# A change to a kernel

A Trainium2 kernel in raw Bass. Each change is traced through the code before it is run; then its result is given, and at the end why.

## The inputs

From the reference program:

~~~python
kernel_name = 'mk_metaformer_d2_conv_nhwc256_8b7306'
~~~

The reference program's inputs, by name, type and shape:

~~~text
x: float32 [8, 32, 32, 256]
L0_conv_Wq: float32 [256, 256]
L0_conv_Wk: float32 [256, 256]
L0_conv_Wv: float32 [256, 256]
L0_conv_Wo: float32 [256, 256]
L0_conv_ln_g: float32 [32]
L0_conv_ln_b: float32 [32]
L0_ffn_W_gat: float32 [256, 16]
L0_ffn_att_src: float32 [4, 4]
L0_ffn_att_dst: float32 [4, 4]
L0_ffn_b_gat: float32 [16]
L0_ffn_ln_gamma: float32 [16]
L0_ffn_ln_beta: float32 [16]
L0_ffn_W1: float32 [4, 256, 512]
L0_ffn_b1: float32 [4, 512]
L0_ffn_W2: float32 [4, 512, 256]
L0_ffn_b2: float32 [4, 256]
L0_ffn_edge_index: int32 [2, 1048576]
L1_conv_rhs: float32 [3, 3, 256, 256]
L1_ffn_W_gat: float32 [256, 16]
L1_ffn_att_src: float32 [4, 4]
L1_ffn_att_dst: float32 [4, 4]
L1_ffn_b_gat: float32 [16]
L1_ffn_ln_gamma: float32 [16]
L1_ffn_ln_beta: float32 [16]
L1_ffn_W1: float32 [4, 256, 512]
L1_ffn_b1: float32 [4, 512]
L1_ffn_W2: float32 [4, 512, 256]
L1_ffn_b2: float32 [4, 256]
L1_ffn_edge_index: int32 [2, 1048576]
~~~

## The kernel

This version passes the check below. Parts that the changes do not touch are left out, as marked.

~~~python
import numpy as np
import concourse.bass as bass
from concourse import mybir
from concourse.alu_op_type import AluOpType as ALU
from contextlib import ExitStack
F32 = mybir.dt.float32
BF16, F16 = mybir.dt.bfloat16, mybir.dt.float16
I32 = mybir.dt.int32
U32 = mybir.dt.uint32
ACT = mybir.ActivationFunctionType
AX = mybir.AxisListType
B, N1, N2, C = 8, 32, 32, 256
L = N1 * N2
M = B * L
P = 128
TPB = L // P
NT = M // P
KK = C // P
H, KD = 8, C // 8
# ... lines 20 to 78 left out
def attention_layer(nc, x_in, x_out, w, qcos_t, qsin_t, cos_t, sin_t, decay_t, ln_g, ln_b, ident_in, blk_in, sel_in):
    with ExitStack() as ctx:
        def sb(name, shape, dt=F32):
            return ctx.enter_context(nc.sbuf_tensor("at_" + name, shape, dt))
        semaphores = Semaphores(nc, ctx)
        def sem(name):
            return semaphores.new("at_" + name)
# ... lines 86 to 91 left out
        ident = sb("ident", [P, P])
# ... lines 93 to 101 left out
        xnT = sb("xnT", [P, KK, L])
# ... lines 103 to 123 left out
        s_ident, s_wt, s_rot_t, s_small, s_cst, s_cen, s_csum = (
            sem(k) for k in ("ident", "wt", "rot_t", "small", "cst", "cen", "csum"))
        s_decay = [sem("decay0"), sem("decay1")]
        s_ring = [sem(f"ring{i}") for i in range(3)]
        s_x, s_xr, s_out, s_turn, s_go, s_go_p = (sem(k) for k in ("x", "xr", "out", "turn", "go", "go_p"))
        s_st, s_ag, s_ve, s_rstd, s_xn, s_tr = (sem(k) for k in ("st", "ag", "ve", "rstd", "xn", "tr"))
        s_proj, s_rot, s_vps, s_vc = (sem(k) for k in ("proj", "rot", "vps", "vc"))
        s_sc, s_a, s_av, s_den, s_sum, s_pow = (sem(k) for k in ("sc", "a", "av", "den", "sum", "pow"))
        s_o, s_dn, s_sqr, s_pq, s_var, s_rsd, s_bc, s_g, s_op = (
            sem(k) for k in ("o", "dn", "sqr", "pq", "var", "rsd", "bc", "g", "op"))
# ... lines 134 to 151 left out
        def _(sp):
# ... lines 153 to 173 left out
            sp.dma_start(ident[:, :], ident_in).then_inc(s_ident, 16)
# ... lines 175 to 249 left out
        def _(act):
            def turn(b, it=None):
# ... lines 252 to 260 left out
                def take_output(u):
# ... lines 262 to 265 left out
                    act.activation(o[:, hq, HALF * qn:HALF * qn + HALF], ps_av[:, :], ACT.Copy).then_inc(s_o, 1)
                def take_v(i):
                    act.wait_ge(s_vps, at(2, 2 + i + 1))
                    bank = ps[slot("v", i)][:, :, :].rearrange("p a l -> p (a l)").rearrange("p (t c) -> p t c", c=C)
                    act.activation(v[:, 4 * i:4 * i + 4, 0:P], bank[:, :, 0:P], ACT.Copy)
                    if main:
                        act.wait_ge(s_vc, at(1, 1))
                    act.activation(vs[:, 4 * i:4 * i + 4, :], bank[:, :, P:C], ACT.Copy).then_inc(s_ring[slot("v", i)], 1)
# ... lines 274 to 286 left out
                for u in range(NQ):
# ... lines 288 to 298 left out
                    if head and u - 1 in TRANS:
                        i = TRANS[u - 1]
                        act.wait_ge(s_tr, at(2, 2 + i + 1))
                        act.activation(xnT[:, :, HALF * i:HALF * i + HALF], ps[slot("tr", i)][:, :, :],
                                       ACT.Copy).then_inc(s_ring[slot("tr", i)], 1)
# ... lines 304 to 422 left out
        def _(pe):
            def turn(b, it=None):
                at, slot, free, drained, main, head, tail = counting(b, it)
                def scores(u):
# ... lines 427 to 429 left out
                    for p in range(2):
                        n = 2 * u + p
                        pe.wait_ge(s_ring[slot("s", n)], free("s", n))
                        for jj in range(2):
                            rows = slice(KD * (2 * p + jj), KD * (2 * p + jj) + KD)
                            ins = pe.matmul(ps[slot("s", n)][:, jj, :], kr[rows, hq, P * kb:P * kb + P],
                                            qr[rows, hq, HALF * qn:HALF * qn + HALF], start=True, stop=True,
                                            tile_position=(KD * (2 * p + jj), 0), skip_group_check=True)
                        ins.then_inc(s_sc, 1)
                def outputs(u, back=0):
# ... lines 440 to 449 left out
                    for j in range(HPQ):
                        h = HPQ * hq + j
                        ins = pe.matmul(ps_av[KD * j:KD * j + KD, :], v[:, kb, KD * h:KD * h + KD],
                                        pr[:, (2 * u + j // 2) % 4, j % 2, :], start=(kb == 0), stop=(kb == 7),
                                        tile_position=(0, KD * j), skip_group_check=True)
                    ins.then_inc(s_av, 1)
                def denominators(k, back=0):
# ... lines 457 to 460 left out
                    for j in range(HPQ):
                        ins = pe.matmul(ps_dn[KD * j:KD * j + KD, :], roots[:, :], size(2 * k, j // 2)[:, j % 2, :],
                                        start=(i == 0), stop=(i == NPAIR // NGR - 1), tile_position=(0, KD * j), skip_group_check=True)
                    ins.then_inc(s_den, 1)
                def project(what, hq, i):
                    pe.wait_ge(s_ring[slot(what, i)], free(what, i))
                    for s in range(2):
                        for k in range(KK):
                            ins = pe.matmul(ps[slot(what, i)][:, s, :], wt[:, 2 * (i // 2) + s, k, P * hq:P * hq + P],
                                            xnT[:, k, HALF * (i % 2):HALF * (i % 2) + HALF], start=(k == 0), stop=(k == KK - 1))
                    ins.then_inc(s_proj, 1)
                def values(i):
                    pe.wait_ge(s_ring[slot("v", i)], free("v", i))
                    for r in range(4):
                        t = 4 * i + r
                        for k in range(KK):
                            ins = pe.matmul(ps[slot("v", i)][:, r // 2, C * (r % 2):C * (r % 2) + C], xnT[:, k, P * t:P * t + P],
                                            wt[:, 4, k, :], start=(k == 0), stop=(k == KK - 1))
                    ins.then_inc(s_vps, 1)
                def variance(g, back=0):
                    pe.wait_ge(s_pq, at(NGR, g + 1 - NGR * back))
                    pe.wait_ge(s_ring[slot("var", g)], free("var", g))
                    pe.matmul(ps[slot("var", g)][KD * g:KD * g + KD, 0, :], blk[:, :], dn[:, :], start=True, stop=True,
                              tile_position=(0, KD * g), skip_group_check=True).then_inc(s_var, 1)
                for u in range(NQ):
# ... lines 486 to 495 left out
                    if tail and u == SPREAD:
                        pe.wait_ge(s_rsd, at(2, 0))
                        for i in range(2):
                            pe.wait_ge(s_ring[slot("bc", i)], free("bc", i))
                            for jj in range(2):
                                rows = slice(KD * (2 * jj + i), KD * (2 * jj + i) + KD)
                                ins = pe.matmul(ps[slot("bc", i)][:, jj, :], sel[rows, :], sd[rows, :], start=True, stop=True,
                                                tile_position=(KD * (2 * jj + i), 0), skip_group_check=True)
# ... lines 504 to 520 left out
                    if head and u in TRANS:
# ... lines 522 to 525 left out
                        for k in range(KK):
                            for r in range(4):
                                ins = pe.transpose(ps[slot("tr", i)][:, k, P * r:P * r + P], xn[:, 4 * i + r, P * k:P * k + P],
                                                   ident[:, :])
# ... lines 530 to 534 left out
                        project("pA", 0, PROJ_A[u])
                    if head and u in VALUES:
                        values(VALUES[u])
            pe.wait_ge(s_cst, 2)
            pe.wait_ge(s_ident, 16)
            pe.wait_ge(s_cen, 1)
            pe.wait_ge(s_small, 16 * (2 + 2 * HPQ))
            turn(-1)
            turn(0)
            with pe.Fori(0, B - 2) as it:
                turn(1, it)
            turn(B - 1)
            turn(B)
def attention_constants():
    half = (1.0 / 10000.0 ** np.linspace(0.0, 1.0, KD // 2).astype(np.float32)).astype(np.float32)
    angle = np.repeat(half, 2)
    index = (np.arange(N1)[:, None] + np.arange(N2)[None, :]).reshape(L).astype(np.float32)
    phase = (index[:, None] * angle[None, :]).astype(np.float32).astype(np.float64)
    sign = np.where(np.arange(KD) % 2 == 0, -1.0, 1.0)
    cos = np.tile(np.cos(phase).T, (HPQ, 1))
    sin = np.tile((np.sin(phase) * sign).T, (HPQ, 1))
    decay = np.log(1.0 - 2.0 ** (-2.0 - 5.0 * np.arange(H) / H))
    d1 = np.abs(np.arange(N1)[:, None] - np.arange(N1)[None, :])
    line = np.exp(d1[None] * decay[:, None, None]).sum(-1)
    total = (line[:, :, None] * line[:, None, :]).reshape(H, L)
    r = KD ** -0.5 / np.sqrt(total)
    qscale = np.repeat(r, KD, axis=0).reshape(KK, P, L).transpose(1, 0, 2)
    part = np.arange(P)
    delta = np.arange(2 * N1 - 4) - (N1 - 4)
    dist = (np.abs(delta[None, :, None] - (part // N2)[:, None, None])
            + np.abs(np.arange(N2)[None, None, :] - (part % N2)[:, None, None]))
    table = np.exp(dist[:, None] * decay[None, :, None, None]).reshape(P, H, MROW)
    head_of = np.arange(P)[:, None] // KD == np.arange(KD)[None, :] % HPQ
    spread = np.arange(P)[:, None] % KD == np.arange(P)[None, :] // KD
    return {k: np.ascontiguousarray(t.astype(np.float32)) for k, t in (
        ("qcos", cos[:, None] * qscale), ("qsin", sin[:, None] * qscale), ("cos", cos), ("sin", sin), ("decay", table),
        ("blk", head_of / KD), ("sel", spread), ("ident", np.eye(P)))}
# ... lines 572 to 577 stand in the diff
EC = NE // P
ECH = 512
HIST = 32
LSEG = 512
LROUNDS = 3
LC = EC // LSEG * 8
SEG = 256
RC = EC // SEG * 8
ROUNDS0 = 4
ROUNDS1 = 0
LATE = 1
PASSES = 6
LATE_CHUNKS = (32, 16)
CHUNKS0 = ROUNDS0 * (RC // 32)
CHUNKS1 = CHUNKS0 + len(LATE_CHUNKS)
CODE_BASE = 0x04000000
JT = 168
IDX = 12
LIST0 = 160
UNITS0 = LIST0 // IDX
RANK = 3
HALVES0 = UNITS0 * IDX // RANK
SPOTS = 4
GROUP = 12
FOUND_GROUP = 8
ABREAST = 3
MORE = 742 * IDX
MT = 512
MTT = MT // P
NBLK = M // MT
HID = 512
MB = HID // P
PAIRS = GE * NBLK
DIRECT = 8
PRE_PAIRS = PAIRS - 24
LOOPED = PAIRS - PRE_PAIRS - DIRECT
BP, BL, BD = (n // GE for n in (PRE_PAIRS, LOOPED, DIRECT))
YB = 2
PRE_NODES = (0, 0, 0, 1, 1, 1, 2, 2, 2, 2, 2, 2, 2, 2, 2, 2)
PRE_ROUND = 13
PRE_LISTS = 33
PRE_LATE = 18
PRE_UNIT = 6
IN_SCAN = 6
IN_CLAMPED = 10
IN_MERGE = 34
def ffn_layer(nc, tag, x_in, x_out, w, consts, tT, ys, hs_rows, found, more, spots):
    with ExitStack() as ctx:
        semaphores = Semaphores(nc, ctx)
        def sem(name):
            return semaphores.new(f"{tag}_s_{name}")
        def tensors(stack):
            def sb(name, shape, dt=F32):
                return stack.enter_context(nc.sbuf_tensor(f"{tag}_{name}", shape, dt))
            return sb
        sb = tensors(ctx)
        ident = sb("ident", [P, P])
        first = sb("first", [P, P])
        above = sb("above", [P, P], F16)
        not_above = sb("not_above", [P, P], F16)
        ones = sb("ones", [P, P], F16)
# ... lines 639 to 645 stand in the diff
        hs = sb("hs", [P, NT, HSW])
        ad = sb("ad", [P, NT, GH])
        state = sb("state", [P, NT, SUMW])
        gates = sb("gates", [P, NT, GE])
        count = sb("count", [P, NT])
        last = sb("last", [P, HSW])
        list0 = sb("list0", [P, LIST0], I32)
        lu = sb("lu", [P, IDX], I32)
        m8 = sb("m8", [P, 8])
        zeros = sb("zeros", [P, 16], I32)
        none = sb("none", [1, ROWW])
        tot = sb("tot", [P, 3])
        top2 = sb("top2", [P, 3])
        n_own, n_all, f1, f2 = (sb(k, [P, 1]) for k in ("n_own", "n_all", "f1", "f2"))
        most, windows, done, shift, t1, units, left = (
            sb(k, [P, 1]) for k in ("most", "windows", "done", "shift", "t1", "units", "left"))
        n_round, n_first, n_rest, n_unit, n_win, n_next = (
            sb(k, [P, 1], I32) for k in ("n_round", "n_first", "n_rest", "n_unit", "n_win", "n_next"))
        w1 = sb("w1", [P, GE, KK, HID])
        w2 = sb("w2", [P, GE, MB, C])
        b1 = sb("b1", [P, GE, MB])
        b2 = sb("b2", [P, GE, C])
        blank = sb("blank", [P, P], BF16)
        tt = sb("tt", [P, 2, KK, MT])
        hid = sb("hid", [P, 2, MB, MT])
        yst = sb("yst", [P, YB, MTT, C])
        with ExitStack() as loaded:
            sb = tensors(loaded)
            src = sb("src", [P, 2, ECH], I32)
            dst = sb("dst", [P, 2, ECH], I32)
        sb = tensors(ctx)
        bits = sb("bits", [P, JT], I32)
        pf = sb("pf", [P, LIST0])
        pb = sb("pb", [P, LIST0], BF16)
        digit = sb("digit", [P, LIST0, 2, 2], F16)
        one = sb("one", [P, 3, RANK, P], F16)
        base = sb("base", [P, P])
        slot = sb("slot", [P, LIST0])
        part_bits = sb("part_bits", [P, LIST0], I32)
        is_at = sb("is_at", [P, RANK, JT], F16)
        sent = sb("sent", [P, 2, RANK, 2 * JT], F16)
        with ExitStack() as el:
            sb = tensors(el)
            key = sb("key", [P, EC])
            fa = sb("fa", [P, ECH])
            fb = sb("fb", [P, ECH])
            ia = sb("ia", [P, ECH], I32)
            ib = sb("ib", [P, ECH], I32)
            ic = sb("ic", [P, ECH], I32)
            picked = sb("picked", [P, LROUNDS * LC])
            m128 = sb("m128", [P, LC])
            lo = sb("lo", [P, RC, 2], BF16)
            hi = sb("hi", [P, RC, 2], BF16)
            cand = sb("cand", [P, RC])
            late = sb("late", [P, LATE * RC])
            segs = sb("segs", [P, EC // SEG])
            lsegs = sb("lsegs", [P, EC // LSEG])
            zero = sb("zero", [P, P], BF16)
            nodes = ExitStack()
            sb = tensors(nodes)
            xt = sb("xt", [P, 2, MTT, C])
            xn = sb("xn", [P, 2, MTT, C])
            xnT = sb("xnT", [P, 2, KK, MT])
            stats = sb("stats", [P, MTT, 6])
            mv = sb("mv", [P, MTT, 2])
            ve = sb("ve", [P, MTT])
# ... lines 712 to 717 stand in the diff
                sb = tensors(sorted_)
                g = sb("g", [P, JT, HSW])
                raw = sb("raw", [P, JT], I32)
                order = sb("order", [P, JT], I32)
                i_src = sb("i_src", [P, JT], I32)
                cf = sb("cf", [P, JT])
                cb = sb("cb", [P, JT], BF16)
                keep = sb("keep", [P, 2, JT])
                ge = sb("ge", [P, NT + 1])
                has = sb("has", [P, NT])
                at_row = sb("at_row", [P, 2, NT])
                i_row = sb("i_row", [P, 2, 2, NT], I32)
                work = sb("work", [P, NT // 2, JT], BF16)
                slot_of = sb("slot_of", [P, 2, JT])
            nodes.close()
            with ExitStack() as hots:
                sb = tensors(hots)
                one_lo = sb("one_lo", [P, 2, HIST, P], BF16)
                one_hi = sb("one_hi", [P, 2, HIST, NT], BF16)
        with ExitStack() as em:
            sb = tensors(em)
            top = sb("top", [P, NT, GH])
            of_last = sb("of_last", [P, NT, GH])
            new = sb("new", [P, NT, GH])
            ym = sb("ym", [P, 2, NT, GH])
            ye = sb("ye", [P, 2, NT, GH])
            cz = sb("cz", [P, NT])
            sum2 = sb("sum2", [P, NT, SUMW])
            rows = sb("rows", [P, JT, ROWW])
            pay = sb("pay", [P, GF, JT])
            tail = ExitStack()
            yb = tail.enter_context(nc.sbuf_tensor(f"{tag}_yb", [P, 3, GE * MTT, C], F32))
            xo = tail.enter_context(nc.sbuf_tensor(f"{tag}_xo", [P, 3, MTT, C], F32))
            xd = tail.enter_context(nc.sbuf_tensor(f"{tag}_xd", [P, BD, MTT, C], F32))
            tail.close()
            res = sb("res", [P, NT, ROWW])
            pen = sb("pen", [P, GH, JT])
            keeps = sb("keeps", [P, GH, JT])
            own = sb("own", [P, JT, SPOTS])
            adj = sb("adj", [P, GH, JT])
            e = sb("e", [P, GH, JT])
            rm = sb("rm", [P, GH, JT])
            xm = sb("xm", [P, 2, GH, JT])
            xe = sb("xe", [P, 2, GH, JT])
        spot = pay[:, :, :].rearrange("p k j -> p (k j)").rearrange("p (k j h) -> p k j h", k=SPOTS, h=GH)
        owned = rows[:, :, :].rearrange("p j c -> p (j c)")[:, 0:SPOTS * JT * GH].rearrange("p (k j h) -> p k j h", k=SPOTS, h=GH)
        starts = xm[:, 0, :, :]
        fac = keeps
        blanks = sent[:, :, :, :].rearrange("p a c j -> p (a c j)").bitcast(F32)[:, JT * GH // 2:JT * GH // 2 + JT * GH]
        tm = new[:, :, :]
        flat_rows = rows[:, :, :].rearrange("p j c -> p (j c)")
        acc, t16 = (flat_rows[:, NT * GF * k:NT * GF * k + NT * GF].rearrange("p (t f) -> p t f", f=GF) for k in range(2))
        spare = pay[:, :, :].rearrange("p k j -> p (k j)")
        t4, s4, beats, is1, is2 = (spare[:, NT * GE * k:NT * GE * k + NT * GE].rearrange("p (t f) -> p t f", f=GE) for k in range(5))
        mean, var, rstd2, nhalf, c1, c2, best, second, v1, v2, euler = (
            spare[:, NT * GE * 5 + NT * k:NT * GE * 5 + NT * k + NT] for k in range(11))
        def bank(name):
            return ctx.enter_context(nc.psum_tensor(f"{tag}_{name}", [P, 512], F32))
        ps_u = [bank(f"pu{i}") for i in range(2)]
        ps_d = [bank(f"pd{i}") for i in range(2)]
        ps_r = [bank(f"pr{i}") for i in range(2)]
# ... lines 779 to 785 stand in the diff
        table = ps_r[1][:, 0:2 * JT]
        s_const, s_mem, s_none, s_vec, s_turn, s_go, s_pgo = (
            sem(k) for k in ("const", "mem", "none", "vec", "turn", "go", "pgo"))
        s_x, s_edges, s_tT = ([sem(f"{k}{i}") for i in range(2)] for k in ("x", "edges", "tT"))
        s_ve, s_sd, s_xn, s_tr, s_xnT, s_h, s_hsb, s_hs, s_free = (
            sem(k) for k in ("ve", "sd", "xn", "tr", "xnT", "h", "hsb", "hs", "free"))
        s_tot, s_top, s_one, s_hist, s_round, s_loop, s_own, s_all, s_nums, s_m8, s_more, s_list0 = (
# ... lines 793 to 798 stand in the diff
        s_up, s_act, s_down, s_ev, s_open, s_fill = (sem(k) for k in ("up", "act", "down", "ev", "open", "fill"))
        s_nwin, s_slots, s_src, s_rout, s_found, s_end, s_again, s_last = (
            sem(k) for k in ("nwin", "slots", "src", "rout", "found", "end", "again", "last"))
        s_e0, s_p0, s_xm, s_xe, s_ym, s_ye, s_m, s_next, s_var, s_rstd, s_dif, s_ex = (
            sem(k) for k in ("e0", "p0", "xm", "xe", "ym", "ye", "m", "next", "var", "rstd", "dif", "ex"))
        s_gat = [sem(f"gat{k}") for k in range(ABREAST)]
        s_fnd = [sem(f"fnd{k}") for k in range(ABREAST)]
        s_put = [sem(f"put{k}") for k in range(SPOTS)]
        s_blanks, s_first, s_spot = sem("blanks"), sem("first"), sem("spot")
        def landed(n, group, k):
            return 16 * group * len(range(k, n // group, ABREAST))
        s_tail = [sem(f"tail{k}") for k in range(3)]
        s_out = [sem(f"out{k}") for k in range(3)]
        s_xd, s_outd = sem("xd"), sem("outd")
        s_comb = sem("comb")
        def exchange_semaphores(k, *more_names):
            return {n: sem(f"{k}_{n}") for n in ("one", "rank", "hit", "sent", "prod") + more_names}
        xa = exchange_semaphores("a")
        xu, xb = (exchange_semaphores(k, "list", "sel") for k in ("u", "b"))
        CONSTS = 16 * 15
        LAST = "last"
        ys_v = ys.rearrange("e m c -> (e m c)").rearrange("(t p x) -> t p x", t=NBLK, p=P)
        STORED = NBLK - BD
        TAIL_ORDER = [d for i in range(DIRECT) for d in [
            ("stored", t) for t in range(-(-i * STORED // DIRECT), -(-(i + 1) * STORED // DIRECT))] + [("direct", i)]]
        edges_v = w["edges"].rearrange("a (p n) -> a p n", p=P)
        found_v = found[0:P * JT, :].rearrange("(p j) c -> p (j c)", j=JT)
        spots_v = [a[0:P * JT, :].rearrange("(p j) c -> p (j c)", j=JT) for a in spots]
        MAXWIN = NE // JT + 1
        MAXUNIT = MORE // IDX
        FIRSTS, RESTS = (LROUNDS * LC - LIST0) // 8, LSEG // 8 - LROUNDS
        block = ctx.enter_context(nc.Block())
        @block.sync
        def _(sp):
            def block_x(b):
                sp.dma_start(xt[:, b % 2, :, :], x_in[MT * b:MT * b + MT, :].rearrange("(t p) c -> p t c", p=P)).then_inc(s_x[b % 2], 16)
            def block_edges(b):
# ... lines 836 to 839 left out
            for into, from_ in ((ident, consts["ident"]), (first, consts["first"]), (above, consts["above"]), (not_above, consts["not_above"]), (places, consts["places"]), (iota, consts["iota_row"]),
                            (part, consts["part"])):
                sp.dma_start(into[:, :], from_).then_inc(s_const, 16)
            sp.dma_start(wg[:, :, 0:GF], w["w_gat"]).then_inc(s_const, 16)
            sp.dma_start(a_s[:, :], w["att_src"].to_broadcast([P, GF])).then_inc(s_const, 16)
            sp.dma_start(a_d[:, :], w["att_dst"].to_broadcast([P, GF])).then_inc(s_const, 16)
            for k, v_ in enumerate((w["b_gat"], w["ln_gamma"], w["ln_beta"])):
                sp.dma_start(vec[:, k, :], v_.to_broadcast([P, GF])).then_inc(s_const, 16)
# ... lines 848 to 928 left out
        def _(pool):
# ... lines 930 to 936 left out
            for b in range(NBLK):
                pool.wait_ge(s_hsb, b + 1)
                pool.dma_start(hs_rows[MT * b:MT * b + MT, :].rearrange("(t p) c -> p t c", p=P),
                               hs[:, MTT * b:MTT * b + MTT, :]).then_inc(s_hs, 16)
# ... lines 941 to 996 left out
        def _(pe):
# ... lines 998 to 1021 left out
            def down(k, r, c, m):
                if c == 0:
                    if r == 0:
                        wait(s_act, m, 4 * LOOPED, 4 * k + 4)
                    if r % 2 == 0:
                        wait(s_fill, m, 2 * LOOPED, 2 * k + 1 + r // 2)
                ins = pe.matmul(ps_d[r // 2][:, C * (r % 2):C * (r % 2) + C], hid[:, k % 2, c, P * r:P * r + P], w2[:, k % GE, c, :],
                                start=False, stop=(c == MB - 1), skip_group_check=True)
                if r % 2 and c == MB - 1:
                    ins.then_inc(s_down, 1)
            def fourths(n, begin, end, m=None):
                for z in range(at[0], at[0] + n):
                    k, q, part_of = begin + z // 16, z // 4 % 4, z % 4
                    if part_of < KK and k < end:
                        up(k, q, part_of, m)
                    if part_of >= KK and begin < k <= end:
                        for c in range(MB // 2):
                            down(k - 1, q, MB // 2 * (part_of - KK) + c, m)
                at[0] += n
            def experts(n, begin, end, m=None):
                fourths(4 * n, begin, end, m)
            def pre(n):
                experts(n, 0, PRE_PAIRS)
            def pre_part(n):
                fourths(n, 0, PRE_PAIRS)
            pe.wait_ge(s_mem, 1)
            pe.wait_ge(s_const, CONSTS)
            for d in ps_d:
                for c in range(4):
                    ins = pe.matmul(d[:, P * c:P * c + P], blank[:, :], blank[:, :], start=(c == 0), stop=(c == 3), skip_group_check=True)
                ins.then_inc(s_open, 1)
            def turned(b):
                pe.wait_ge(s_xn, b + 1)
                if b >= 1:
                    pe.wait_ge(s_xnT, 2 * b)
                for c in range(KK):
                    for t in range(MTT):
                        ins = pe.transpose(ps_r[c][:, P * t:P * t + P], xn[:, b % 2, t, P * c:P * c + P], ident[:, :])
# ... lines 1060 to 1078 stand in the diff
                    ins = pe.matmul(hist, one_hi[:, q % 2, j:j + 2, :].rearrange("p a b -> p (a b)"),
                                    one_lo[:, q % 2, j:j + 2, :].rearrange("p a b -> p (a b)"), start=False, stop=False,
                                    skip_group_check=True)
                ins.then_inc(s_hist, 1)
            def histogram(s_at):
                for q in range(RC // HIST):
                    chunk(q, HIST, s_at(q))
            pre(PRE_LISTS)
            def spread(a, n, width):
                return a.unsqueeze(1).to_broadcast([P, n, width])
            def empty_table():
                return pe.matmul(table.rearrange("p (k j) -> p k j", k=4), blank[:, :], spread(blank[:, 0:JT // 2], 4, JT // 2),
                                 start=True, stop=False, skip_group_check=True)
            def begin(h):
                pe.matmul(rank, above[:, :], one[:, h % 3, :, :], start=False, stop=False, skip_group_check=True)
                for c in range(RANK - 1):
                    ins = pe.matmul(rank[:, c + 1:RANK, :], ones[:, :], spread(one[:, h % 3, c, :], RANK - 1 - c, P),
                                    start=False, stop=False, skip_group_check=True)
                return ins
            def complete(h):
                pe.matmul(rank, not_above[:, :], one[:, h % 3, :, :], start=False, stop=False, skip_group_check=True)
                for c in range(1, RANK):
                    pe.matmul(rank[:, 0:c, :], ones[:, :], spread(one[:, h % 3, c, :], c, P),
                              start=False, stop=False, skip_group_check=True)
            def products(h):
                for c in range(RANK):
                    ins = pe.matmul(table, one[:, h % 3, c, :], sent[:, h % 2, c, :], start=False, stop=False, skip_group_check=True)
                return ins
            pe.matmul(rank, blank[:, :], spread(blank[:, :], RANK, P), start=True, stop=False, skip_group_check=True)
            empty_table()
            for h in range(HALVES0):
                pe.wait_ge(xa["one"], h + 1)
                begin(h).then_inc(xa["rank"], 1)
                if h >= 1:
                    pe.wait_ge(xa["sent"], h)
                    products(h - 1).then_inc(xa["prod"], 1)
                pre_part(1)
# ... lines 1116 to 1120 left out
            def unit_products(x, n):
# ... lines 1122 to 1137 left out
                pe.matmul(table[:, 0:P], blank[:, :], blank[:, :], start=False, stop=True, skip_group_check=True).then_inc(s_slots, 1)
            pe.wait_ge(s_hsb, NBLK)
            pe.matmul(hist.rearrange("p (k j) -> p k j", k=2), zero[:, :], spread(zero[:, :], 2, P), start=True, stop=False,
                      skip_group_check=True)
            for r in range(ROUNDS1):
                pre(PRE_ROUND)
# ... lines 1144 to 1146 left out
            pre(PRE_UNIT)
            unit_products(xu, n_u)
            for r in range(ROUNDS1, ROUNDS0):
                pre(PRE_ROUND)
                histogram(lambda q: r * (RC // HIST) + q + 1)
            pre(PRE_LATE)
# ... lines 1153 to 1158 left out
            pe.matmul(hist.rearrange("p (k j) -> p k j", k=2), zero[:, :], spread(zero[:, :], 2, P), start=False, stop=True,
                      skip_group_check=True).then_inc(s_loop, 1)
            pe.wait_ge(s_summed, 1)
            for k in range(2):
                ins = pe.matmul(turned_hist, sums[:, P * k:P * k + P], ident[:, NT * k:NT * k + NT], start=(k == 0), stop=(k == 1),
                                skip_group_check=True)
# ... lines 1165 to 1168 left out
            with pe.Fori(0, n) as m:
# ... lines 1170 to 1173 left out
                pe.matmul(rank, first[:, :], spread(base[:, :], RANK, P), start=True, stop=False, skip_group_check=True)
# ... lines 1175 to 1181 left out
        def _(act):
# ... lines 1183 to 1206 left out
            def evict(k, q, m):
# ... lines 1208 to 1210 left out
                act.activation(yst[:, k % YB, 2 * q:2 * q + 2, :], ps_d[q][:, :].rearrange("p (r c) -> p r c", c=C),
                               ACT.Copy).then_inc(s_ev, 1)
                if q == 1:
                    wait(s_ev, m, 2 * LOOPED, 2 * k + 2)
                    e = k % GE
                    act.dma_start(ys_v[k // GE, :, MTT * C * e:MTT * C * e + MTT * C],
                                  yst[:, k % YB, :, :].rearrange("p r c -> p (r c)")).then_inc(s_y[k % YB], 16)
            def fill(k, q, m):
                if k >= 1:
                    wait(s_ev, m, 2 * LOOPED, 2 * k - 1 + q)
                act.activation(ps_d[q][:, :].rearrange("p (r c) -> p r c", c=C),
                               b2[:, k % GE, :].unsqueeze(1).to_broadcast([P, 2, C]), ACT.Copy).then_inc(s_fill, 1)
            def experts(n, begin, end, m=None):
                for z in range(at[0], at[0] + n):
                    k, q = begin + z // 4, z % 4
                    if k < end:
                        gelu(k, q, m)
                    if begin < k <= end and q % 2 and m is not LAST:
                        evict(k - 1, q // 2, m)
                    if k < end and q % 2:
                        fill(k, q // 2, m)
                at[0] += n
            def pre(n):
                experts(n, 0, PRE_PAIRS)
            act.wait_ge(s_const, CONSTS)
            act.wait_ge(s_open, 2)
            for b in range(NBLK):
                s = b % 2
                act.wait_ge(s_ve, b + 1)
                act.activation(sd[:, :], ve[:, :], ACT.Sqrt).then_inc(s_sd, 1)
                act.wait_ge(s_tr, b + 1)
                if b >= 2:
                    act.wait_ge(s_h, b - 1)
                    act.wait_ge(s_tT[s], 16 * (b // 2))
                for c in range(KK):
                    act.activation(xnT[:, s, c, :], ps_r[c][:, :], ACT.Copy).then_inc(s_xnT, 1)
                act.wait_ge(s_xnT, 2 * b + 2)
                act.dma_start(tT[b, :, :, :].rearrange("p k l -> p (k l)"),
                              xnT[:, s, :, :].rearrange("p k l -> p (k l)")).then_inc(s_tT[s], 16)
                if b == 2:
# ... lines 1251 to 1257 stand in the diff
            for r in range(ROUNDS0):
                pre(PRE_ROUND)
            pre(PRE_LATE)
            pre(4 * PRE_PAIRS + 4 - at[0])
            act.wait_ge(s_nwin, 1)
            n = act.value_load(n_win[0:1, 0:1], min_val=1, max_val=MAXWIN)
            with act.Fori(0, n) as m:
                at[0] = 0
                every = 4 * LOOPED + 4
                def loop(z):
                    experts(z - at[0], PRE_PAIRS, PRE_PAIRS + LOOPED, m)
                loop(IN_SCAN)
                act.wait_ge(s_xm, m + 1)
                act.sem_inc(s_go, 1)
                act.activation(xe[:, :, :, :], xm[:, :, :, :], ACT.Exp).then_inc(s_xe, 1)
                act.activation(rows[:, :, 0:GH].rearrange("p j h -> p h j"), rm[:, :, :], ACT.Copy).then_inc(s_m, 1)
                loop(IN_CLAMPED)
                act.wait_ge(s_e0, m + 1)
                act.sem_inc(s_go, 1)
                act.activation(ye[:, :, :, :], ym[:, :, :, :], ACT.Exp).then_inc(s_p0, 1)
                loop(IN_MERGE)
                act.wait_ge(s_ym, m + 1)
                act.sem_inc(s_go, 1)
                act.activation(ye[:, :, :, :], ym[:, :, :, :], ACT.Exp).then_inc(s_ye, 1)
                loop(every)
            for k in range(2):
                act.wait_ge(s_t[k], n * (16 * BL // 2) + 16 * (BP // 2 + 1))
                act.sem_inc(s_go, 1)
                load_tokens(BP + BL + k)
            at[0] = 0
            experts(4 * (PAIRS - PRE_PAIRS - LOOPED) + 4, PRE_PAIRS + LOOPED, PAIRS, LAST)
            act.wait_ge(s_comb, len(TAIL_ORDER))
        @block.vector
        def _(dve):
            steps = [0]
            def then(ins):
                steps[0] += 1
                ins.then_inc(s_vec, 1)
                dve.wait_ge(s_vec, steps[0])
# ... lines 1297 to 1303 left out
            def moments(b):
                dve.wait_ge(s_x[b % 2], 16 * (b // 2 + 1))
                for t in range(MTT):
                    ins = dve.bn_stats(stats[:, t, :], xt[:, b % 2, t, :])
                then(ins)
                for t in range(MTT):
                    ins = dve.bn_aggr(mv[:, t, :], stats[:, t, :])
                then(ins)
                dve.tensor_scalar(ve[:, :], mv[:, :, 1], 1e-5, None, ALU.add).then_inc(s_ve, 1)
            def normal(b):
                dve.wait_ge(s_sd, b + 1)
                then(dve.reciprocal(rstd[:, :], sd[:, :]))
                if b >= 2:
                    dve.wait_ge(s_tr, b - 1)
                for t in range(MTT):
                    ins = dve.tensor_scalar(xn[:, b % 2, t, :], xt[:, b % 2, t, :], mv[:, t, 0:1], rstd[:, t:t + 1],
                                            ALU.subtract, ALU.mult)
                ins.then_inc(s_xn, 1)
            def drain(b):
                dve.wait_ge(s_h, b + 1)
                tiles = slice(MTT * b, MTT * b + MTT)
                dve.tensor_copy(hs[:, tiles, :], h_node[:, :, 0:HSW])
                then(dve.tensor_copy(ad[:, tiles, :], h_node[:, :, HSW:HSW + GH]))
                dve.nop().then_inc(s_hsb, 1)
            def scan(c):
                dve.wait_ge(s_edges[c % 2], 32 * (c // 2 + 1))
                s, cols = c % 2, slice(ECH * c, ECH * c + ECH)
                other, kept = ic[:, :].bitcast(F32), code[:, cols].bitcast(F32)
                dve.tensor_scalar(ib[:, :], dst[:, s, :], M - 1, 13, ALU.bitwise_and, ALU.logical_shift_left)
                dve.tensor_scalar(fa[:, :], dst[:, s, :].bitcast(U32), float(M), None, ALU.is_lt)
                then(dve.tensor_scalar(ia[:, :], src[:, s, :], float(-M), float(M - 1), ALU.max, ALU.min))
                then(dve.tensor_scalar(ia[:, :], ia[:, :], M - 1, None, ALU.bitwise_and))
                dve.scalar_tensor_tensor(code[:, cols], ia[:, :], CODE_BASE, ib[:, :], ALU.bitwise_or, ALU.bitwise_or)
                for k in range(ECH // SEG):
                    part_of, n_seg = slice(SEG * k, SEG * k + SEG), c * (ECH // SEG) + k
                    dve.scalar_tensor_tensor(fb[:, part_of], ia[:, part_of], float(M - 1), fa[:, part_of], ALU.is_equal, ALU.mult,
                                             accum_out=segs[:, n_seg:n_seg + 1])
                then(dve.scalar_tensor_tensor(other, ia[:, :], float(M - 1), fa[:, :], ALU.not_equal, ALU.mult,
                                              accum_out=lsegs[:, c:c + 1]))
                dve.scalar_tensor_tensor(key[:, cols], dst[:, s, :], 1.0, fb[:, :], ALU.add, ALU.mult)
                then(dve.tensor_tensor(kept, kept, other, ALU.mult))
                dve.nop().then_inc(s_free, 1)
# ... lines 1346 to 1351 stand in the diff
                                       AX.X, ALU.add))
            dve.nop().then_inc(s_wx, 1)
            for b in range(NBLK):
                moments(b)
                scan(b)
                normal(b)
                if b >= 1:
                    drain(b - 1)
            drain(NBLK - 1)
            restart()
            then(dve.tensor_reduce(tot[:, 0:1], lsegs[:, :], AX.X, ALU.max))
            then(dve.tensor_scalar(fa[:, 0:EC // SEG], segs[:, :], -8.0 * (ROUNDS0 + LATE), 0.0, ALU.add, ALU.max))
            then(dve.tensor_reduce(tot[:, 1:2], fa[:, 0:EC // SEG], AX.X, ALU.add))
            then(dve.tensor_scalar(fa[:, 0:EC // SEG], segs[:, :], -8.0 * ROUNDS0, 0.0, ALU.add, ALU.max))
            then(dve.tensor_scalar(fa[:, 0:EC // SEG], fa[:, 0:EC // SEG], 8.0 * LATE, None, ALU.min))
            then(dve.tensor_reduce(tot[:, 2:3], fa[:, 0:EC // SEG], AX.X, ALU.add))
            dve.nop().then_inc(s_tot, 1)
            def hot(into, digit, q, n, first, width):
                cols = slice(first, first + width)
                return dve.tensor_tensor(into[:, q % 2, 0:width, :].rearrange("p j (a b) -> p j a b", b=2),
                                         iota[:, 0:n].rearrange("p (a b) -> p a b", b=2).unsqueeze(1).to_broadcast([P, width, n // 2, 2]),
                                         digit[:, cols, :].unsqueeze(2).to_broadcast([P, width, n // 2, 2]), ALU.is_equal)
            def hots(q, first, width):
                hot(one_lo, lo, q, P, first, width)
                hot(one_hi, hi, q, NT, first, width).then_inc(s_one, 1)
            def eights_of_key(into):
                for q in range(EC // SEG):
                    ins = dve.max(into[:, 8 * q:8 * q + 8], key[:, SEG * q:SEG * q + SEG])
                then(ins)
                for q in range(EC // SEG):
                    part_of = key[:, SEG * q:SEG * q + SEG]
                    ins = dve.match_replace(part_of, into[:, 8 * q:8 * q + 8], part_of, 0.0)
                then(ins)
            def eight(at, of):
                then(dve.max(cand[:, at:at + 8], of))
                return dve.match_replace(of, cand[:, at:at + 8], of, 0.0)
# ... lines 1388 to 1604 left out
            then(dve.tensor_tensor(top[:, :, :], hs[:, :, GF:HSW], ad[:, :, :], ALU.add))
            leaky(top[:, :, :], top[:, :, :], tm)
            then(dve.tensor_tensor(of_last[:, :, :], ad[:, :, :], last[:, GF:HSW].unsqueeze(1).to_broadcast([P, NT, GH]), ALU.add))
# ... lines 1608 to 1610 left out
            then(dve.tensor_copy(state[:, :, GH:SUMW], hs[:, :, 0:GF]))
            n = dve.value_load(n_win[0:1, 0:1], min_val=1, max_val=MAXWIN)
            dve.sem_clear(s_vec)
            with dve.Fori(0, n) as m:
# ... lines 1615 to 1642 left out
                then(dve.tensor_tensor(e[:, :, :], g[:, :, GF:HSW].rearrange("p j h -> p h j"), adj[:, :, :], ALU.add))
# ... lines 1644 to 1658 left out
                for k in range(GF):
# ... lines 1660 to 1723 left out
            then(dve.tensor_tensor(acc, acc, vec[:, 0:1, :].to_broadcast([P, NT, GF]), ALU.add))
            then(dve.tensor_reduce(mean, acc, AX.X, ALU.add))
            then(dve.tensor_scalar(mean, mean, 1.0 / GF, None, ALU.mult))
            then(dve.tensor_tensor(acc, acc, over(mean, GF), ALU.subtract))
            then(dve.tensor_tensor(t16, acc, acc, ALU.mult))
            then(dve.tensor_reduce(var, t16, AX.X, ALU.add))
            then(dve.tensor_scalar(var, var, 1.0 / GF, 1e-5, ALU.mult, ALU.add))
            dve.nop().then_inc(s_var, 1)
            dve.wait_ge(s_rstd, 1)
            then(dve.tensor_tensor(acc, acc, over(rstd2, GF), ALU.mult))
            then(dve.tensor_tensor(acc, acc, vec[:, 1:2, :].to_broadcast([P, NT, GF]), ALU.mult))
            then(dve.tensor_tensor(acc, acc, vec[:, 2:3, :].to_broadcast([P, NT, GF]), ALU.add))
# ... lines 1736 to 1764 left out
            for i, (kind, t) in enumerate(TAIL_ORDER):
                if kind == "stored":
                    b = t % 3
                    dve.wait_ge(s_tail[b], 32 * (t // 3 + 1))
                    for q in range(GE):
                        for r in range(MTT):
                            ins = dve.scalar_tensor_tensor(xo[:, b, r, :], yb[:, b, MTT * q + r, :], gates[:, MTT * t + r, q:q + 1],
                                                           xo[:, b, r, :], ALU.mult, ALU.add)
                        then(ins)
                else:
                    k, d, q = PRE_PAIRS + LOOPED + t, t // GE, t % GE
                    for r in range(MTT):
# ... lines 1777 to 1779 left out
                        ins = dve.scalar_tensor_tensor(xd[:, d, r, :], ps_d[r // 2][:, C * (r % 2):C * (r % 2) + C],
                                                       gates[:, MTT * (STORED + d) + r, q:q + 1], xd[:, d, r, :], ALU.mult, ALU.add)
# ... lines 1782 to 1789 left out
def conv_layer(nc, x_in, x_out, rhs_in, ident_in):
    with ExitStack() as ctx:
        def sb(name, shape, dt=F32):
            return ctx.enter_context(nc.sbuf_tensor(f"cv_{name}", shape, dt))
        semaphores = Semaphores(nc, ctx)
        def sem(name):
            return semaphores.new(f"cv_s_{name}")
        ident = sb("ident", [P, P])
# ... lines 1798 to 1820 left out
        s_ident, s_rhs_in, s_mem, s_wm, s_wa, s_w, s_vec = (sem(k) for k in ("ident", "rhs_in", "mem", "wm", "wa", "w", "vec"))
        s_x = [sem(f"x{k}") for k in range(4)]
        s_out = [sem(f"out{k}") for k in range(4)]
        s_ve, s_rstd, s_am, s_aa, s_q, s_tr, s_pad, s_o, s_y, s_read = (
            sem(k) for k in ("ve", "rstd", "am", "aa", "q", "tr", "pad", "o", "y", "read"))
        block = ctx.enter_context(nc.Block())
        @block.sync
        def _(sp):
# ... lines 1829 to 1831 left out
            sp.dma_start(ident[:, :], ident_in).then_inc(s_ident, 16)
# ... lines 1833 to 1870 left out
        def _(act):
            act.wait_ge(s_mem, 2)
            def padded(b):
                s = b % 2
                for t in range(TPB):
# ... lines 1876 to 1880 left out
                    for dx in range(3):
                        to, of = max(0, 1 - dx), max(0, dx - 1)
                        n = N2 - abs(dx - 1)
                        ins = act.activation(pad[:, s, :, dx, rows, to:to + n], tile[:, :, :, of:of + n], ACT.Copy)
# ... lines 1885 to 1888 left out
        def _(dve):
            steps = [0]
            def then(ins):
                steps[0] += 1
                ins.then_inc(s_vec, 1)
                dve.wait_ge(s_vec, steps[0])
# ... lines 1895 to 1938 left out
            then(dve.tensor_copy(identb[:, :], ident[:, :]))
# ... lines 1940 to 1995 left out
def build(nc, a, out):
# ... lines 1997 to 2005 left out
    consts = {n: a[n] for n in ("ident", "first", "above", "not_above", "places", "iota_row", "part", "iota")}
# ... lines 2007 to 2010 left out
    attention_layer(nc, a["x"], x1, a["w_att"], a["qcos"], a["qsin"], a["cos"], a["sin"], a["decay"], a["ln_g"], a["ln_b"],
                    a["ident"], a["blk"], a["sel"])
    gated_experts(0, x1, x2)
    conv_layer(nc, x2, x3, a["rhs"], a["ident"])
    gated_experts(1, x3, out)
def kernel(**inputs):
# ... lines 2017 to 2040 left out
    for layer in range(2):
# ... lines 2042 to 2048 left out
        for name in ("att_src", "att_dst", "b_gat", "ln_gamma", "ln_beta"):
            arrays[t + name] = inputs[f + name].reshape(1, GF)
# ... lines 2051 to 2056 left out
~~~

## The check

Each version is built for the chip and then run in the instruction-level simulator with its race detector on. The run must end, and the outputs must be finite and agree with the reference within bounds. A version can fail by a data race, a semaphore race, a deadlock, NaN or inf, wrong values, a read of memory that it has not written, or a refusal by the build. The simulator fills memory that was never written with NaN and refuses most reads of bytes that still belong to an earlier tile.

## Change 1, to the kernel above

~~~diff
--- before.py
+++ after.py
@@ -572,6 +572,7 @@
 GH, GE = 4, 4
 GF = GH * GE
 HSW = GF + GH
+HEADS = P // 4
 SUMW = GH + GF
 ROWW = GH + SUMW
 NE = 1048576
@@ -639,7 +640,7 @@
         places = sb("places", [P, JT], F16)
         iota = sb("iota", [P, P], BF16)
         part = sb("part", [P, 3])
-        wg = sb("wg", [P, KK, GF + 2 * GH])
+        wg = sb("wg", [P, KK, HEADS])
         a_s = sb("a_s", [P, GF])
         a_d = sb("a_d", [P, GF])
         vec = sb("vec", [P, 3, GF])
@@ -712,6 +713,7 @@
             sd = sb("sd", [P, MTT])
             rstd = sb("rstd", [P, MTT])
             tmp = sb("tmp", [P, MTT, GF])
+            hT = sb("hT", [P, P])
             with ExitStack() as coded:
                 code = tensors(coded)("code", [P, EC], I32)
             with ExitStack() as sorted_:
@@ -779,7 +781,8 @@
         ps_h, ps_c = bank("ph"), bank("pc")
         iota_ps = ps_c[:, 0:P]
         sums = late[:, 0:2 * P]
-        h_node = ps_h[:, 0:MTT * (GF + 2 * GH)].rearrange("p (t f) -> p t f", f=GF + 2 * GH)
+        h_node = ps_h[:, 0:MTT * HEADS].rearrange("p (t f) -> p t f", f=HEADS)
+        h_cols = ps_h[:, 2 * P:3 * P]
         hist = ps_h[:, 0:2 * P]
         turned_hist = ps_h[:, 2 * P:2 * P + NT]
         rank = ps_r[0][:, 0:RANK * P].rearrange("p (a b) -> p a b", b=P)
@@ -793,6 +796,7 @@
             sem(k) for k in ("tot", "top", "one", "hist", "round", "loop", "own", "all", "nums", "m8", "more", "list0"))
         s_m128, s_rest, s_wx = sem("m128"), sem("rest"), sem("wx")
         s_w = sem("w")
+        s_hT, s_hTs = sem("hT"), sem("hTs")
         s_summed, s_counted = sem("summed"), sem("counted")
         s_t = [sem("t0"), sem("t1")]
         s_y = [sem(f"y{k}") for k in range(YB)]
@@ -1060,19 +1064,24 @@
                 ins.then_inc(s_tr, 1)
             def heads(b):
                 pe.wait_ge(s_xnT, 2 * b + 2)
+                if b == 0:
+                    pe.wait_ge(s_wx, 1)
+                for c in range(KK):
+                    for t in range(MTT):
+                        ins = pe.matmul(h_cols[HEADS * t:HEADS * t + HEADS, :], wg[:, c, :], xnT[:, b % 2, c, P * t:P * t + P],
+                                        start=(c == 0), stop=(c == KK - 1), tile_position=(0, HEADS * t), skip_group_check=True)
+                ins.then_inc(s_hT, 1)
+            def heads_by_row(b):
+                pe.wait_ge(s_hTs, b + 1)
                 if b >= 1:
                     pe.wait_ge(s_hsb, b)
-                else:
-                    pe.wait_ge(s_wx, 1)
-                for t in range(MTT):
-                    for c in range(KK):
-                        ins = pe.matmul(h_node[:, t, :], xnT[:, b % 2, c, P * t:P * t + P], wg[:, c, :],
-                                        start=(c == 0), stop=(c == KK - 1))
-                ins.then_inc(s_h, 1)
+                pe.transpose(ps_h[:, 0:P], hT[:, :], ident[:, :]).then_inc(s_h, 1)
             for b in range(NBLK):
                 turned(b)
-                pre(PRE_NODES[b])
+                pre(max(PRE_NODES[b] - 1, 0))
                 heads(b)
+                pre(min(PRE_NODES[b], 1))
+                heads_by_row(b)
             def chunk(q, width, one_at):
                 pe.wait_ge(s_one, one_at)
                 for j in range(0, width, 2):
@@ -1251,7 +1260,10 @@
                     for k in range(2):
                         act.wait_ge(s_tT[k], 16)
                         load_tokens(k)
-                pre(PRE_NODES[b])
+                pre(max(PRE_NODES[b] - 1, 0))
+                act.wait_ge(s_hT, b + 1)
+                act.activation(hT[:, :], h_cols, ACT.Copy).then_inc(s_hTs, 1)
+                pre(min(PRE_NODES[b], 1))
             pre(PRE_LISTS)
             pre(HALVES0 // 2)
             pre(PRE_UNIT)
@@ -1346,6 +1358,7 @@
             dve.wait_ge(s_mem, 1)
             dve.wait_ge(s_const, CONSTS)
             then(dve.tensor_copy(iota_ps, iota[:, :]))
+            then(dve.memset(wg[:, :, GF + 2 * GH:HEADS], 0.0))
             for k, by in enumerate((a_s, a_d)):
                 then(dve.tensor_tensor(tmp[:, 0:KK, :], wg[:, :, 0:GF], by[:, :].unsqueeze(1).to_broadcast([P, KK, GF]), ALU.mult))
                 then(dve.tensor_reduce(wg[:, :, GF + GH * k:GF + GH * k + GH], tmp[:, 0:KK, :].rearrange("p t (h e) -> p t h e", e=GE),
~~~

### Trace

1. The diff, hunk by hunk.
   - `HEADS = P // 4` = 32.
   - `wg` grows from [P, 2, 24] to [P, 2, 32].
   - New SBUF tensor `hT` [P, P] in the `nodes` stack.
   - `h_node` becomes 4 x 32 columns, `ps_h[:, 0:128]`. New `h_cols` is `ps_h[:, 256:384]`.
   - New semaphores `s_hT`, `s_hTs`.
   - PE: `heads(b)` writes `h_cols` in four column tiles. `heads_by_row(b)` transposes `hT` into `ps_h[:, 0:P]`. The wait on `s_hsb` moves into the second, and `pre` is split.
   - ACT: a copy `h_cols` -> `hT`, and the same `pre` split.
   - DVE: memset of `wg[:, :, 24:32]`.

2. Values. GF = 16, HSW = 20. For tile t, `wg[:, c, :]` is stationary, K = 128 and M = 32, and the moving operand has 128 columns. Output partition 32t+f, column p, holds feature f of row p. The transpose puts it at partition p, column 32t+f, which is `h_node[p, t, f]`. `drain` reads f = 0..19 and 20..23. At t = 0, 2 and 3 the columns start at 0, 64 and 96. The layout is right.

3. Does c outside t break accumulation? At c = 0 each of four matmuls has `start=True` on its own quadrant. The Trainium skill's PSUM page says the clear covers the bank times the written quadrants only, so t = 1 does not clear t = 0. At c = 1 each quadrant adds. Old `h_node` data stays, since only bits are cleared. The tile position (0, 32t) equals the output's start partition, 0/32/64/96. This closes.

4. Are all 32 columns of `wg` written before PE reads? The DMA writes 0:16, the two DVE reductions 16:24, the new memset 24:32. All go through `then` before `dve.nop().then_inc(s_wx, 1)`, and `heads(0)` waits `s_wx` 1. Closed by that line.

5. `hT` handoff. ACT waits `s_hT` >= b+1, copies, and increments `s_hTs`; PE waits `s_hTs` >= b+1 before the transpose. For b = 0 these values are 1 and 1; for b = 7, 8 and 8; for b = 15, 16 and 16. Can ACT overwrite `hT` while transpose b-1 reads it? `s_hT` = b+1 comes from a matmul issued after that transpose, and matmuls complete in program order. Can `heads(b)` overwrite `h_cols` while ACT still reads block b-1? PE has already waited `s_hTs` >= b in `heads_by_row(b-1)`. Both close.

6. `xnT` reuse: ACT at b >= 2 waits `s_h` >= b-1, which is raised by the transpose of block b-2, after the matmuls that read the slot. It holds.

7. Deadlock? For b = 2, PRE_NODES is 0, so both splits are pre(0), pre(0). For b = 7 the value is 2: pre(1), then pre(1) on both queues. PE's second pre(1) at unit z needs only gelus and fills of earlier units on the printed `down` waits, and ACT issued those before waiting for `s_hT`. The waits of `up` are left out. `heads(b)` waits on no DVE drain. `heads_by_row(b)` waits `s_hsb` >= b, produced by `drain(b-1)`, which needs `s_h` >= b from the previous transpose. No cycle appears.

8. Space. `hT` adds 512 bytes and `wg` 64. `el` with `nodes` and `code` is 49600 + 25008 + 32768 = 107376 bytes, then 107888. The `em` branch reaches 39424 + 69632 = 109056 bytes at the tail buffers, so it stays the peak, and that peak moves by only 64 bytes. The `hots` pair, 24 KiB, overlays `xt`, `xn`, `xnT` and stops before `hT`. This does not point at a refusal.

9. What did the removed wait protect? Before, `heads(b)` for b >= 1 had `pe.wait_ge(s_hsb, b)` before any write to `ps_h`. Now `heads(b)` has only `pe.wait_ge(s_xnT, 2 * b + 2)`. Yet `h_cols` is in the same 2 KiB bank as `h_node`: columns 256:384 and 0:128 of one [P, 512] F32 tensor.

10. Does something else order `drain(b-1)` before `heads(b)`? DVE runs `moments(b)`, `scan(b)`, `normal(b)`, then `drain(b-1)`. For b = 1, `normal(1)` raises `s_xn` to 2. PE then transposes and raises `s_tr` to 2, ACT copies and raises `s_xnT` to 4, and PE starts `heads(1)`. Nothing on that chain waits for `s_hsb` 1, which is raised after the two reads of `h_node` in `drain(0)`. Those reads come after `s_xn` = 2 on DVE, so the chain gives them no earlier bound. For b = 8 the chain is the same with 9, 9 and 18; for b = 15, with 16, 16 and 32. The extra wait `s_h` >= b-1 in ACT speaks only of the PE transpose of block b-2.

11. The new ACT read of `h_cols` has the same gap. `act.wait_ge(s_hT, b + 1)` implies `heads(b)`, not `drain(b-1)`, so an ACT read and a DVE read of this bank are also unordered.

12. Do disjoint columns excuse it? The PSUM page says a TensorE write and a VectorE read on one bank and quadrant collide even at disjoint columns, and read against read as well; it asks for semaphores by bank. `heads(b)` writes all four quadrants and `drain` reads all 128 partitions. The bytes do not overlap, and in usual timing the two short DVE copies end before the eight transposes and two ACT copies do. That makes an actual overlap unlikely, but it is no ordering.

13. The later `hist` and `turned_hist` uses of `ps_h` stay behind `pe.wait_ge(s_hsb, NBLK)`. The transpose into `ps_h[:, 0:P]` is behind `pe.wait_ge(s_hsb, b)`. These are sound.

14. Weighing: arithmetic, initialisation, handoffs and progress hold. The fault met first is the bank access from b = 1 on, PE writing `h_cols` unordered with DVE reading `h_node`, followed by the ACT/DVE read pair. The forecast is a reported PSUM bank race; the remaining doubt is whether the check compares banks or only bytes and actual times.

Verdict before the run: it fails with a data race (chance of passing: 35 in 100).

### Result

The version failed with a data race.

~~~text
PsumBankConflict: PSUM bank conflict (core 0): PE WRITE(l0_ph) and the earlier DVE READ(l0_ph) both use PSUM bank 6, partitions 0-31, and nothing orders them: the earlier instruction is DVE instruction #922 and engine PE is only synchronized with DVE instructions through #920.
Prior Instruction I-12574 : DVE TensorCopy out=[dt.float32@l0_ad_set:[[256, 128], [1, 16]]] in=[dt.float32@l0_ph_set+20:[[512, 128], [32, 4], [1, 4]]]  update:S[l0_s_vec]++1
Current Instruction I-6338 :  PE Matmult wait:S[l0_s_xnT]>=4 out=[dt.float32@l0_ph_set+256:[[512, 32], [1, 128]]] in=[dt.float32@l0_xnT_set+1024:[[2048, 128], [1, 128]], dt.float32@l0_wg_set:[[64, 128], [1, 32]]] start_tensor_calc=True stop_tensor_calc=False tile_size=(128, 32) tile_position=(0, 0) 
~~~

## Trying a fix

Steps 9 and 10 found this fault: `PE Matmult wait:S[l0_s_xnT]>=4` is the first matmul of `heads(1)`, and DVE `#922` is the `ad` copy of `drain(0)`, both in bank 6. PE needs `s_hsb` before it writes `h_cols`; that wait also orders step 11's ACT read.

~~~diff
--- before.py
+++ after.py
@@ -1067,4 +1067,6 @@
                 if b == 0:
                     pe.wait_ge(s_wx, 1)
+                else:
+                    pe.wait_ge(s_hsb, b)
                 for c in range(KK):
                     for t in range(MTT):
@@ -1074,6 +1076,4 @@
             def heads_by_row(b):
                 pe.wait_ge(s_hTs, b + 1)
-                if b >= 1:
-                    pe.wait_ge(s_hsb, b)
                 pe.transpose(ps_h[:, 0:P], hT[:, :], ident[:, :]).then_inc(s_h, 1)
             for b in range(NBLK):
~~~

`heads(b)` now follows `drain(b-1)`; `s_hT` carries that order to the ACT copy, and the later transpose follows in PE order. `drain(b-1)` needs `s_h` >= b, raised by the previous transpose, and `normal(b)`, whose `Sqrt` ACT issues before its new waits, so no cycle appears. Counts and space do not change. What remains is a fault in the transposed layout or the split `pre` that the first stop hid; a pass is likely. Chance of passing: 89 in 100.

The patched version passed the check.

The pass confirms that `pe.wait_ge(s_hsb, b)` ahead of the matmuls cures the reported conflict and that the run ends; the patched version was not run on a chip. It gives up the overlap of the column matmuls, and of the ACT copy behind them, with `drain(b-1)`. Taking the wait out of `heads_by_row` loses no order, since PE has already waited in `heads`; neither hunk was run alone.

## Why change 1 failed

The deciding rule goes by bank and quadrant, whatever the columns; the PSUM page of the Trainium skill states it. Before the change, `pe.wait_ge(s_hsb, b)` stood in `heads` ahead of every write to `ps_h` for b >= 1.

A run of the failing version on a chip could go wrong: the page reports error 1004 and wrong read data when such accesses overlap, disjoint columns included. How often these two would overlap was not run.

The trace in hindsight. Steps 9 and 10 decided it: the wait that left `heads`, the shared bank, and a semaphore chain that never covers `drain(b-1)`. Steps 9 and 10 hold, and so does the bank rule in step 12. In step 4, the DMA of `wg[:, :, 0:GF]` does not go through `then`: DVE and PE both wait for `s_const` to reach `CONSTS` before they use `wg`, so the conclusion stands. The byte sums 107376 and 107888 of step 8 recount. Step 7 rested partly on the left-out waits of `up`, and the timing remark in step 12 was a guess. The result settles the doubt of step 14: the check compares banks, since the columns are disjoint. The ACT read of step 11 was not reported by itself; in the patched version it is ordered after `drain(b-1)` through `s_hT`, which PE raises after its wait for `s_hsb`.

To carry over. When a change adds a PSUM region beside an existing one and moves a wait past the new writes, check by bank and quadrant that every other engine's access to the old region is still ordered before or after them, even if the columns are disjoint.
